# A change to a kernel

A Trainium2 kernel in raw Bass. Each change is traced through the code before it is run; then its result is given, and at the end why.

## The inputs

From the reference program:

~~~python
kernel_name = 'mk_xattn_ffn_d1_seqx_r2_1772a6'
~~~

The reference program's inputs, by name, type and shape:

~~~text
x: float32 [4, 2048, 512]
ctx_1024: float32 [4, 154, 512]
L0_xattn_Wq: float32 [1024, 512]
L0_xattn_Wk: float32 [512, 512]
L0_xattn_Wv: float32 [256, 512]
L0_xattn_Wo: float32 [512, 512]
L0_xattn_lam: float32 []
L0_xattn_g: float32 [512]
L0_ffn_ln1_g: float32 [512]
L0_ffn_ln1_b: float32 [512]
L0_ffn_w1: float32 [2048, 512]
L0_ffn_b1: float32 [2048]
L0_ffn_ln2_g: float32 [2048]
L0_ffn_ln2_b: float32 [2048]
L0_ffn_w2: float32 [512, 2048]
L0_ffn_b2: float32 [512]
~~~

## The kernel

This version passes the check below. Parts that the changes do not touch are left out, as marked.

~~~python
import math
from contextlib import ExitStack
import concourse.bass as bass
from concourse import mybir
F32 = mybir.dt.float32
F16 = mybir.dt.float16
ALU = mybir.AluOpType
ACT = mybir.ActivationFunctionType
AX = mybir.AxisListType
P = 128
D = 512
KD = D // P
BATCH, T, S = 4, 2048, 154
H, KV, DH = 16, 8, 32
HID = 2048
JH = HID // P
TB = 512
TT = TB // P
NBLK = BATCH * T // TB
BLK_PER_BATCH = T // TB
UNITS = 2 * H
KUNITS = 2 * KV
QM = UNITS * DH // P
UPT = P // DH
SR = S - P
SPAD = P + DH
STK = 3 * DH
STKM = STK + 2
MSCALE = 64.0
WSCALE = 256.0
ASCALE = 16.0
PSCALE = 1024.0
VSCALE = 16.0
OSCALE = PSCALE * VSCALE
EPS = 1e-5
LAMBDA_INIT = 0.8 - 0.6 * math.exp(-0.3 * 12)
UPB = 3
TBLK = -(-UNITS // UPB)
NT = TT * TBLK
TSTEP = 4
ORDER = [m for p in range(QM // 2) for m in (p, p + QM // 2)]
STEPS = [(w[0], int(w[1])) for w in (
    "q0 q1 s0 q2 s1 v0 s2 v1 s3 v2 s4 a0 v3 q3 l0 s5 v4 q4 l1 s6 a1 v5 q5 s7 v6 a2 v7 a3").split()]
WFIRST = 13
PROLOGUE = [(w.rstrip("0123456789"), int(w.lstrip("tqmrxys") or 0)) for w in (
    " ".join(f"t{n}" for n in range(18)) + " xs t18 t19 xr t20 t21 xt t22 t23 q0 t24 t25 q1 t26 t27 q2 t28 t29 "
    "q3 t30 t31 q4 ys r0 m0 yr q5 m1 q6 q7 yt m2 m3").split()]
MSHARE = [range(0, 8), range(8, 20), range(20, 32), range(32, NT)]
QLATE = 6
WCHUNK = 4
TFIRST = 1
TLAST = TFIRST + -(-NT // TSTEP) - 1
PAIR = 2 * UPT
QDMA = 3 * UPT * 16
def key_unit(slot):
    u = UPT * ORDER[slot // UPT] + slot % UPT
    return u // H * KV + (u % H) // (H // KV)
def maxima_beside(j):
    first = TSTEP * (j - TFIRST)
    return list(range(max(first, 0), max(min(first + TSTEP, NT), 0)))
def wait(eng, sem, c, per, k):
    if isinstance(c, int) and c * per + k <= 0:
        return
    eng.wait_ge(sem, c * per + k)
def build(nc, x, ctx, wq, wk, wv, wo, lam, g, ln1_g, ln1_b, w1, b1, ln2_g, ln2_b, w2, b2, out):
    x_blk = x.rearrange("b t d -> (b t) d").rearrange("(c s p) d -> c p s d", s=TT, p=P)
    out_blk = out.rearrange("b t d -> (b t) d").rearrange("(c s p) d -> c p s d", s=TT, p=P)
    k_store = nc.dram_tensor("k_store", (STKM, KUNITS, BATCH, SPAD), F16, kind="Internal").ap()
    v_store = nc.dram_tensor("v_store", (BATCH, P, KV * DH + QM // 2 * P), F32, kind="Internal").ap()
    VM = KV * DH
    with ExitStack() as es:
        def sb(name, shape, dt):
            return es.enter_context(nc.sbuf_tensor(name, shape, dt))
        def sem(name):
            return es.enter_context(nc.semaphore(name))
        ps = es.enter_context(nc.psum_tensor("ps", [P, 8, 512], F32))
        B_SREST, B_Q, B_O, B_L = 4, 5, 6, 7
        def value_banks(gi):
            return (B_SREST, TT - 1) if gi == QM - 1 else (B_O, B_L)
        def query_bank(n):
            return B_L if n in (1, QM - 1) else B_Q
        B_H = 4
        wqT_hi, wqT_lo = sb("wqT_hi", [P, KD, 2 * H * DH], F16), sb("wqT_lo", [P, KD, 2 * H * DH], F16)
        woT_hi, woT_lo = sb("woT_hi", [P, KD, D], F16), sb("woT_lo", [P, KD, D], F16)
        w1T, w2T = sb("w1T", [P, KD, HID], F16), sb("w2T", [P, JH, D], F16)
        ident, ident16 = sb("ident", [P, P], F32), sb("ident16", [P, P], F16)
        ones, ones_rest = sb("ones", [P, P], F32), sb("ones_rest", [P, P], F16)
        neghalf = sb("neghalf", [P, TT], F32)
        neglam = sb("neglam", [P, 1], F32)
        vec_src = [(b1, JH), (ln2_g, JH), (ln2_b, JH), (g, KD), (ln1_g, KD), (ln1_b, KD)]
        NV = sum(n for _, n in vec_src)
        vec_cols = sb("vec_cols", [P, NV], F32)
        vec_at = [sum(n for _, n in vec_src[:i]) for i in range(len(vec_src))]
        bias1, g2_col, b2ln_col, g_col, g1_col, b1ln_col = (
            vec_cols[:, at:at + n] for at, (_, n) in zip(vec_at, vec_src))
        wabs, wmean = sb("wabs", [P, 2, WCHUNK], F32), sb("wmean", [P, 2], F32)
        wtotal = sb("wtotal", [P, 2], F32)
        wscale, wstep = sb("wscale", [P, 2], F32), sb("wstep", [P, 2], F32)
        b1ln16 = sb("b1ln16", [P, KD, 2], F16)
        g2_row, out_const = sb("g2_row", [P, D], F32), sb("out_const", [P, D], F32)
        k_max, k_att = sb("k_max", [P, KUNITS, SPAD], F16), sb("k_att", [P, KUNITS, SPAD], F16)
        v_att = sb("v_att", [P, VM + QM // 2 * P], F32)
        stack_raw = sb("stack_raw", [P, UNITS * TB // 2], F32)
        stack = stack_raw[:].bitcast(F16).rearrange("p (u t) -> p u t", u=UNITS)
        ctxT = stack_raw[:, 0:KD * BATCH * S].rearrange("p (k b s) -> p k b s", k=KD, b=BATCH)
        o1 = KD * BATCH * S
        wkT = stack_raw[:, o1:o1 + KD * D].rearrange("p (k n) -> p k n", k=KD)
        wvT = stack_raw[:, o1 + KD * D:o1 + KD * (D + VM)].rearrange("p (k n) -> p k n", k=KD)
        o2 = o1 + KD * (D + VM)
        NSTG = 5
        stage = stack_raw[:, o2:o2 + NSTG * D].rearrange("p (n d) -> p n d", n=NSTG)
        arena = sb("arena", [P, 2 * HID * D // P], F32)
        w1n = arena[:, 0:JH * D].rearrange("p (r d) -> p r d", r=JH)
        w2n = arena[:, JH * D:2 * JH * D].rearrange("p (r h) -> p r h", r=KD)
        cut = [0]
        def part(words):
            cut[0] += words
            assert cut[0] <= 2 * HID * D // P
            return arena[:, cut[0] - words:cut[0]]
        x_in = part(TT * D).rearrange("p (s d) -> p s d", s=TT)
        q32 = part(2 * TB).rearrange("p (b t) -> p b t", b=2)
        xrows16 = part(KD * TB).bitcast(F16).rearrange("p (e k t) -> p e k t", e=2, k=KD)
        xhat = part(TT * D).rearrange("p (s d) -> p s d", s=TT)
        x_res = part(TT * D).rearrange("p (s d) -> p s d", s=TT)
        probs_words = 2 * 5 * TB
        probs_raw = part(probs_words)
        probs = probs_raw.rearrange("p (b n t) -> p b n t", b=2, n=5)
        p16 = sb("p16", [P, 2, 2, TB], F16)
        gelu_t = probs_raw[:, 0:2 * TB].rearrange("p (b t) -> p b t", b=2)
        gsq_t = probs_raw[:, 2 * TB:4 * TB].rearrange("p (b t) -> p b t", b=2)
        gg16 = probs_raw[:, 4 * TB:7 * TB].bitcast(F16).rearrange("p (b e t) -> p b e t", b=3, e=2)
        acc = probs_raw[:, 7 * TB:9 * TB].rearrange("p (e t) -> p e t", e=2)
        negmax = probs_raw[:, 9 * TB:9 * TB + TT * UNITS].rearrange("p (t u) -> p t u", t=TT)
        negmax16 = probs_raw[:, 9 * TB + TT * UNITS:9 * TB + TT * (UNITS + P // 2)].bitcast(F16).rearrange(
            "p (t e u) -> p t e u", t=TT, u=UNITS)
        attn16 = part(KD * TB).bitcast(F16).rearrange("p (e k t) -> p e k t", e=2, k=KD)
        rows16 = sb("rows16", [P, 2, KD, TB], F16)
        q16 = sb("q16", [P, 2, 2, TB], F16)
        q_pair = [rows16[:, 0, :, :].rearrange("p (n e) t -> p n e t", e=2), q16]
        attn_raw = sb("attn_raw", [P, 9 * TB], F32)
        attn = attn_raw[:, 0:2 * TB].rearrange("p (b t) -> p b t", b=2)
        attn_sq = attn_raw[:, 2 * TB:4 * TB].rearrange("p (b t) -> p b t", b=2)
        o_first, l_first, cross_a, cross_b, l_prod = (attn_raw[:, n * TB:(n + 1) * TB] for n in range(4, 9))
        sq_acc = sb("sq_acc", [P, TB], F32)
        negmaxT = sq_acc[0:2 * UNITS, 0:TB // 2].bitcast(F16)
        signs = attn_raw[:, 0:4 * TB].bitcast(F16).rearrange("p (n e t) -> p n e t", n=4, e=2)
        tern = attn_raw[:, 4 * TB:6 * TB].bitcast(F16).rearrange("p (n t) -> p n t", n=4)
        k16 = attn_raw[:, 0:KV * BATCH * SPAD // 2].bitcast(F16).rearrange(
            "p (m e b s) -> p m e b s", m=KUNITS // UPT, e=2, b=BATCH)
        vec_rows = sq_acc[0:NV, 0:P]
        v_new = attn_raw[:, 6 * TB:].rearrange("p (b n) -> p b n", b=2)
        bias_sums = attn_raw[:, TB:TB + 4 * JH].rearrange("p (e j) -> p e j", e=2)
        ln2_rows = attn_raw[0:4, 0:D]
        pick = sq_acc[0:4, P:3 * P].rearrange("p (e n) -> p e n", e=2)
        krows = k_att[0:2]
        ln2_16 = sb("ln2_16", [P, 2, 2, JH], F16)
        stats = sb("stats", [P, 2, TT, 6], F32)
        gate = sb("gate", [P, 1], F32)
        table = sb("table", [P, 2], F32)
        mv = sb("mv", [P, 2, TT, 2], F32)
        var = sb("var", [P, 4, TT], F32)
        rstd = sb("rstd", [P, 4, TT], F32)
        rms_scale = sb("rms_scale", [P, TT], F32)
        mean_g, meansq_g, var_g = sb("mean_g", [P, TT], F32), sb("meansq_g", [P, TT], F32), sb("var_g", [P, TT], F32)
        scale_g, shift_g = sb("scale_g", [P, TT], F32), sb("shift_g", [P, TT], F32)
        s_ident0, s_ident, s_consts = sem("ident_zero"), sem("ident_ready"), sem("consts_ready")
        s_vec, s_vect, s_vecc = sem("vectors_loaded"), sem("vectors_transposed"), sem("vectors_copied")
        s_w = [sem(f"ffn_weights_loaded{n}") for n in range(2 * WCHUNK)]
        s_stage = [sem(f"stage_loaded{n}") for n in range(NSTG)]
        s_tile, s_tile_hi, s_tile_out = sem("tile_transposed"), sem("tile_hi"), sem("tile_out")
        s_gcol = sem("g_scaled")
        s_kv, s_k_hi, s_k_lo = sem("kv_product"), sem("k_hi"), sem("k_lo")
        s_kst, s_vst = sem("k_stored"), [sem("v_stored0"), sem("v_stored1")]
        s_krst, s_vnew = sem("key_rows_stored"), sem("v_new")
        s_krows, s_v0 = sem("key_rows"), sem("v_cleared")
        s_aabs = sem("abs_summed_by_scalar")
        s_abs, s_abssum, s_scale = sem("abs_summed"), sem("abs_total"), sem("scale_step")
        s_sign, s_ternT, s_ternC = sem("sign_ready"), sem("ternary_transposed"), sem("ternary_copied")
        s_tern = [sem("even_ternary_ready"), sem("odd_ternary_ready")]
        s_b1ln, s_l2, s_pick, s_lnrow, s_lncopy, s_spread, s_bias, s_rows = (sem(n) for n in (
            "b1ln_split", "ln2_split", "pick_ready", "ln2_product", "ln2_copied", "ln2_spread", "bias_ready", "rows_ready"))
        s_xin, s_xres, s_kmax, s_katt, s_vatt = (sem(n) for n in (
            "x_in_loaded", "x_res_loaded", "k_max_loaded", "k_att_loaded", "v_att_loaded"))
        s_st1, s_ag1, s_var1, s_rstd1, s_xhat1 = (sem(n) for n in (
            "ln1_stats", "ln1_aggr", "ln1_var", "ln1_rstd", "ln1_rows"))
        s_xt, s_xt_hi, s_xt_lo = sem("x_transposed"), sem("x_hi"), sem("x_lo")
        s_q, s_q_hi, s_q_lo = sem("q_product"), sem("q_hi"), sem("q_lo")
        s_pair_seen = sem("q_pair_seen")
        s_qst = [sem("even_pair_stacked"), sem("odd_pair_stacked")]
        s_t, s_tmax, s_nmhi, s_nmlo, s_nmt, s_nmc, s_nmst = (sem(n) for n in (
            "row_scores", "row_max", "negmax_hi", "negmax_lo", "negmax_transposed", "negmax_copied", "negmax_stacked"))
        s_s, s_p, s_r_hi, s_r_lo, s_pv, s_ol1, s_o2, s_ol2, s_inv, s_att = (sem(n) for n in (
            "scores", "probs", "rest_probs_hi", "rest_probs_lo", "values_done", "first_copied", "second_values_read", "second_read", "inverse_sum", "attn_ready"))
        s_q32, s_y, s_diff = sem("q_copied"), sem("ffn_out_read"), sem("attn_unscaled")
        s_att_hi, s_att_lo, s_sq, s_sqsum = sem("attn_hi"), sem("attn_lo"), sem("attn_square"), sem("attn_square_sum")
        s_rms, s_var2, s_rstd2, s_rsc = sem("rms_sum"), sem("rms_var"), sem("rms_rstd"), sem("rms_scaled")
        s_wo, s_mid, s_st2, s_ag2, s_var3, s_rstd3, s_xhat2 = (sem(n) for n in (
            "out_projected", "mid_ready", "ln2_stats", "ln2_aggr", "ln2_var", "ln2_rstd", "ln2_rows"))
        s_ht, s_ht_hi, s_ht_lo = sem("h_transposed"), sem("h_hi"), sem("h_lo")
        s_f1, s_gelu, s_gsq, s_gg_hi, s_gg_lo, s_acc = (sem(n) for n in (
            "hidden", "gelu", "gelu_square", "gelu_hi", "gelu_lo", "gelu_summed"))
        s_f2, s_sums, s_gln, s_rstd4, s_const, s_out, s_stored = (sem(n) for n in (
            "ffn_out", "gelu_sums", "gelu_ln_step", "gelu_rstd", "const_added", "out_ready", "out_stored"))
        s_gstep, s_gscaled, s_shift = sem("gelu_ln_small_step"), sem("gelu_ln_scaled"), sem("shift_added")
        tiles = [(ctx[b, r:r + n, :], n, "ctx", (b, r)) for b in range(BATCH) for r, n in ((0, P), (P, SR))]
        tiles += [(wk[r * P:(r + 1) * P, :], P, "wk", r) for r in range(D // P)]
        tiles += [(wv[r * P:(r + 1) * P, :], P, "wv", r) for r in range(VM // P)]
        tiles += [(wq[r * P:(r + 1) * P, :], P, "wq", r) for r in range(QM)]
        tiles += [(wo[r * P:(r + 1) * P, :], P, "wo", r) for r in range(KD)]
        N_KV_TILES = 2 * BATCH + D // P + VM // P
        KGRP = [(m, pair) for m in range(KUNITS * DH // P) for pair in range(BATCH // 2)]
        NTERN = 2 * JH
        NVEC = len(vec_src) + 2
        T_WQ, T_WO = N_KV_TILES, N_KV_TILES + QM
        TERN_BANK = (4, 6)
        WLAG = 1
        VEC_AT = N_KV_TILES - 3
        def keys_beside(n):
            return [g for g in range(len(KGRP)) if T_WQ + g // 2 == n]
        def sums_beside(n, odd):
            return [g for g in range(odd, 2 * WCHUNK, 2) if T_WQ + WLAG + g == n]
        def values_beside(n):
            return [b for b in range(BATCH) if T_WQ + len(KGRP) // 2 + b == n]
        def ternary_out(copy, n):
            src = ps[:, TERN_BANK[n % 2], 0:TB // 2].bitcast(F16).rearrange("p (k r) -> p k r", k=KD)
            if n < JH:
                return copy(w1T[:, :, n * P:(n + 1) * P], src)
            r, q = divmod(n - JH, KD)
            return copy(w2T[:, KD * q:KD * q + KD, r * P:(r + 1) * P], src)
        def ffn_piece(g):
            return arena[:, g * JH * D // WCHUNK:(g + 1) * JH * D // WCHUNK]
        def natural(n):
            if n < JH:
                return w1n[:, n, :], 0
            r, q = divmod(n - JH, KD)
            return w2n[:, r, q * D:(q + 1) * D], 1
        block = es.enter_context(nc.Block())
        @block.sync
        def _(sp):
            def store_keys(m):
                sp.wait_ge(s_k_lo, 2 * m + 2)
                for c3, e in enumerate((0, 0, 1)):
                    dst = k_store[DH * c3:DH * c3 + DH, UPT * m:UPT * m + UPT, :, :]
                    sp.dma_start(dst.rearrange("d u b s -> u d (b s)"), k16[:, m, e, :, :].rearrange(
                        "p b s -> p (b s)")).then_inc(s_kst, 16)
# ... lines 246 to 281 left out
            def batch_of(c):
                return c // BLK_PER_BATCH if isinstance(c, int) else sp.snap(c // BLK_PER_BATCH)
            def load_k_max(c, b):
                wait(sp, s_t, c, NT, 0)
                sp.dma_start(k_max[0:STKM], k_store[:, :, b, :]).then_inc(s_kmax, 16)
            def load_kv_att(c, b):
                wait(sp, s_pv, c, QM, 0)
                sp.dma_start(k_att[0:STKM], k_store[:, :, b, :]).then_inc(s_katt, 16)
                sp.dma_start(v_att[:], v_store[b]).then_inc(s_vatt, 16)
            def load_x_in(c):
                wait(sp, s_xt, c, TT, 0)
                sp.dma_start(x_in, x_blk[c]).then_inc(s_xin, 16)
            def load_x_res(c):
                wait(sp, s_stored, c, 16 * TT, 0)
                sp.dma_start(x_res, x_blk[c]).then_inc(s_xres, 16)
            def stack_queries(c, p, before):
                wait(sp, s_q_lo, c, QM, 2 * p + 2)
                if before is not None:
                    sp.sem_inc(s_pair_seen, 1)
                    wait(sp, s_s, before, 2 * QM, 4 * p + 4)
                for i in range(UPT):
                    slots = stack[:, PAIR * p:PAIR * (p + 1), :].rearrange("p (n i) t -> p n i t", n=2)
                    for c3, e in enumerate((0, 1, 0)):
                        sp.dma_start(slots[DH * c3:DH * c3 + DH, :, i, :],
                                     q_pair[p % 2][DH * i:DH * i + DH, :, e, :]).then_inc(s_qst[p % 2], 16)
            def stack_maxima(c):
                wait(sp, s_nmc, c, 1, 1)
                for e in range(2):
                    sp.dma_start(stack[STK + e:STK + e + 1, :, :],
                                 negmaxT[UNITS * e:UNITS * (e + 1), :]).then_inc(s_nmst, 16)
            def store(c):
                for tt in range(TT):
                    wait(sp, s_out, c, TT, tt + 1)
                    sp.dma_start(out_blk[c][:, tt, :], x_res[:, tt, :]).then_inc(s_stored, 16)
            def iteration(i, ahead, ahead2):
# ... lines 317 to 321 left out
                if ahead:
                    for p in range(QLATE // 2):
                        stack_queries(i + 1, p, i)
                load_x_res(i)
                if ahead:
                    for p in range(QLATE // 2, QM // 2):
                        stack_queries(i + 1, p, i)
                    load_kv_att(i + 1, b)
# ... lines 330 to 342 left out
        def _(pool):
            def setup():
                pool.memset(ident[:], 0.0).then_inc(s_ident0, 1)
                pool.wait_ge(s_ident0, 1)
                pool.affine_select(out=ident[:], in_=ident[:], compare_op=ALU.not_equal, fill=1.0, base=0,
                                   pattern=[[-1, P]], channel_multiplier=1).then_inc(s_ident, 1)
                pool.memset(neghalf[:], -0.5).then_inc(s_ident, 1)
                pool.wait_ge(s_ident, 2)
            def power(slot, ready, done, c, parts=1):
                for n in range(parts):
                    cols = slice(n * TT // parts, (n + 1) * TT // parts)
                    wait(pool, ready, c, parts, n + 1)
                    pool.tensor_tensor(rstd[:, slot, cols], var[:, slot, cols], neghalf[:, cols], ALU.pow).then_inc(done, 1)
            def q_lo(c, n):
                wait(pool, s_q_hi, c, QM, n + 1)
                pair = q_pair[n // 2 % 2]
                pool.tensor_tensor(pair[:, n % 2, 1, :], q32[:, n % 2, :], pair[:, n % 2, 0, :],
                                   ALU.subtract).then_inc(s_q_lo, 1)
            def sum_squares(c, mp):
                if mp == 0:
                    return
                wait(pool, s_sq, c, KD, mp + 1)
                if mp == 1:
                    wait(pool, s_rms, c, 1, 0)
                    pool.tensor_tensor(sq_acc[:], attn_sq[:, 0, :], attn_sq[:, 1, :], ALU.add).then_inc(s_sqsum, 1)
                else:
                    wait(pool, s_sqsum, c, KD - 1, mp - 1)
                    pool.tensor_tensor(sq_acc[:], sq_acc[:], attn_sq[:, mp % 2, :], ALU.add).then_inc(s_sqsum, 1)
            def add_constant(c):
                wait(pool, s_xhat2, c, TT, TT)
                for tt in range(TT):
                    ins = pool.tensor_tensor(x_res[:, tt, :], x_res[:, tt, :], out_const[:], ALU.add)
                ins.then_inc(s_const, 1)
            def sum_gelu(c, j):
                wait(pool, s_gsq, c, JH, j + 1)
                if j == 1:
                    wait(pool, s_sums, c, 1, 0)
                    for e, src in ((0, gelu_t), (1, gsq_t)):
                        ins = pool.tensor_tensor(acc[:, e, :], src[:, 0, :], src[:, 1, :], ALU.add)
                else:
                    wait(pool, s_acc, c, JH - 1, j - 1)
                    for e, src in ((0, gelu_t), (1, gsq_t)):
                        ins = pool.tensor_tensor(acc[:, e, :], acc[:, e, :], src[:, j % 2, :], ALU.add)
                ins.then_inc(s_acc, 1)
            def iteration(i, ahead, ahead2):
# ... lines 388 to 395 left out
                if ahead:
                    q_lo(i + 1, QLATE)
                power(2, s_var3, s_rstd3, i, 2)
                if ahead:
                    for n in range(QLATE + 1, QM):
                        q_lo(i + 1, n)
                add_constant(i)
# ... lines 403 to 405 left out
            def ternary(n):
                pool.wait_ge(s_sign, n + 1)
                if n >= 4:
                    pool.wait_ge(s_ternT, n - 3)
                pool.tensor_tensor(tern[:, n % 4, :], signs[:, n % 4, 0, :], signs[:, n % 4, 1, :],
                                   ALU.subtract).then_inc(s_tern[1], 1)
# ... lines 412 to 429 left out
        def _(act):
            def setup():
                act.wait_ge(s_consts, 1)
                for n, (_, rows, kind, at) in enumerate(tiles):
# ... lines 434 to 438 left out
                    elif kind in ("wk", "wv"):
                        dst = wkT if kind == "wk" else wvT
                        act.copy(dst[:, :, at * P:(at + 1) * P], bank).then_inc(s_tile_hi, 1)
                    elif kind == "wq":
                        act.mul(wqT_hi[:, :, at * P:(at + 1) * P], bank, WSCALE).then_inc(s_tile_hi, 1)
                    else:
                        act.wait_ge(s_gcol, 1)
                        for k in range(KD):
# ... lines 447 to 462 left out
            def x_hi(c):
                for tt in range(TT):
                    wait(act, s_xt, c, TT, tt + 1)
                    act.copy(xrows16[:, 0, :, tt * P:(tt + 1) * P],
                             ps[:, tt, :].rearrange("p (k t) -> p k t", k=KD)).then_inc(s_xt_hi, 1)
            def q_hi(c, n):
                p = n // 2
                wait(act, s_q, c, QM, n + 1)
                if n >= 2:
                    wait(act, s_q_lo, c, QM, n - 1)
                if n % 2 == 0:
                    wait(act, s_qst[p % 2], c, QDMA * QM // 4, QDMA * (p // 2))
                if n == 0:
                    wait(act, s_f1, c - 1, JH, 0)
                act.mul(q32[:, n % 2, :], ps[:, query_bank(n), :], 1.0 / WSCALE).then_inc(s_q32, 1)
                wait(act, s_q32, c, QM, n + 1)
                act.copy(q_pair[p % 2][:, n % 2, 0, :], q32[:, n % 2, :]).then_inc(s_q_hi, 1)
            def copy_first(c, gi):
                if gi % 2:
                    return
                wait(act, s_pv, c, QM, gi + 1)
                wait(act, s_ol2, c, KD, gi // 2)
                act.copy(o_first, ps[:, B_O, :])
                act.copy(l_first, ps[:, B_L, :]).then_inc(s_ol1, 1)
            def exponentials(c, gi):
                buf = gi % 2
                wait(act, s_s, c, 2 * QM, 2 * gi + 1)
                if gi >= 2:
                    wait(act, s_pv, c, QM, gi - 1)
                act.activation(probs[:, buf, 0:2, :], ps[:, 0:2, :], ACT.Exp).then_inc(s_p, 1)
                wait(act, s_s, c, 2 * QM, 2 * gi + 2)
                act.activation(probs[:, buf, 2:5, :], ps[:, 2:5, :], ACT.Exp).then_inc(s_p, 1)
                wait(act, s_p, c, 2 * QM, 2 * gi + 2)
                act.mul(p16[:, buf, 0, :], probs[:, buf, 4, :], PSCALE).then_inc(s_r_hi, 1)
            def attn_hi(c, mp):
                wait(act, s_att, c, KD, mp + 1)
                act.mul(attn16[:, 0, mp, :], attn[:, mp % 2, :], ASCALE / OSCALE).then_inc(s_att_hi, 1)
                if mp == 1:
                    wait(act, s_rms, c, 1, 0)
                elif mp >= 2:
                    wait(act, s_sqsum, c, KD - 1, mp - 1)
                act.activation(attn_sq[:, mp % 2, :], attn[:, mp % 2, :], ACT.Square,
                               scale=1.0 / OSCALE).then_inc(s_sq, 1)
            def h_hi(c, ahead):
                wait(act, s_ht, c, 1, 1)
                if ahead:
                    wait(act, s_qst[0], c + 1, QDMA * QM // 4, QDMA * QM // 4)
                for k in range(KD):
                    act.activation(rows16[:, 0, k, :], ps[:, B_H + k, :], ACT.Identity,
                                   scale=g1_col[:, k:k + 1]).then_inc(s_ht_hi, 1)
# ... lines 513 to 525 left out
            def load_table(function):
                act.activation(table[:, 1:2], table[:, 0:1], function)
            def iteration(i, ahead, ahead2):
# ... lines 529 to 537 left out
                if ahead:
                    for n in range(QLATE, QM):
                        q_hi(i + 1, n)
                load_table(ACT.Gelu)
# ... lines 542 to 564 left out
        def _(dve):
            def setup():
# ... lines 567 to 588 left out
                for n, (_, rows, kind, at) in enumerate(tiles):
# ... lines 590 to 612 left out
                    for b in values_beside(n):
# ... lines 614 to 618 left out
                        for e in range(2):
                            if e:
                                dve.wait_ge(s_vnew, 9 * b + 5)
                            for i in range(UPT):
# ... lines 623 to 626 left out
                                if e == 0:
                                    dve.tensor_scalar(hi, src, VSCALE, None, ALU.mult).then_inc(s_vnew, 1)
                                else:
                                    dve.scalar_tensor_tensor(lo, src, VSCALE, hi, ALU.mult, ALU.subtract).then_inc(s_vnew, 1)
                dve.tensor_copy(b1ln16[:, :, 0], b1ln_col).then_inc(s_b1ln, 1)
# ... lines 632 to 664 left out
            def ternary_vectors():
                dve.wait_ge(s_lnrow, 1)
                dve.tensor_copy(ln2_rows, ps[0:4, 0, :]).then_inc(s_lncopy, 1)
                dve.wait_ge(s_bias, 1)
                dve.tensor_copy(bias_sums[:, 0, :], ps[:, 3, 0:2 * JH]).then_inc(s_bias, 1)
                parts = bias_sums[:, 0, :].rearrange("p (j e) -> p j e", e=2)
                dve.wait_ge(s_bias, 2)
                dve.tensor_tensor(bias_sums[:, 1, 0:JH], parts[:, :, 0], parts[:, :, 1], ALU.add).then_inc(s_bias, 1)
                dve.wait_ge(s_bias, 3)
                dve.scalar_tensor_tensor(bias1, bias_sums[:, 1, 0:JH], wstep[:, 0:1], bias1, ALU.mult,
                                         ALU.add).then_inc(s_bias, 1)
                dve.wait_ge(s_spread, 1)
                dve.tensor_copy(g2_row[:], ps[:, 1, :]).then_inc(s_rows, 1)
                dve.scalar_tensor_tensor(out_const[:], ps[:, 2, :], wstep[:, 1:2], out_const[:], ALU.mult,
                                         ALU.add).then_inc(s_rows, 1)
            def ln1_stats(c):
                wait(dve, s_xin, c, 16, 16)
                for tt in range(TT):
                    ins = dve.bn_stats(stats[:, 0, tt, :], x_in[:, tt, :])
                ins.then_inc(s_st1, 1)
                wait(dve, s_st1, c, 1, 1)
                dve.memset(gate[:], 0.0)
                for tt in range(TT):
                    ins = dve.bn_aggr(mv[:, 0, tt, :], stats[:, 0, tt, :])
                ins.then_inc(s_ag1, 1)
                wait(dve, s_ag1, c, 1, 1)
                dve.tensor_scalar(var[:, 0, :], mv[:, 0, :, 1], EPS, None, ALU.add).then_inc(s_var1, 1)
            def ln1_rows(c):
                wait(dve, s_rstd1, c, 1, 1)
                for tt in range(TT):
                    dve.tensor_scalar(x_in[:, tt, :], x_in[:, tt, :], mv[:, 0, tt, 0:1], rstd[:, 0, tt:tt + 1],
                                      ALU.subtract, ALU.mult).then_inc(s_xhat1, 1)
            def x_lo(c):
                for tt in range(TT):
                    wait(dve, s_xt_hi, c, TT, tt + 1)
                    cols = slice(tt * P, (tt + 1) * P)
                    dve.tensor_tensor(xrows16[:, 1, :, cols], ps[:, tt, :].rearrange("p (k t) -> p k t", k=KD),
                                      xrows16[:, 0, :, cols], ALU.subtract).then_inc(s_xt_lo, 1)
            def row_max(c, tb):
                b, tt = divmod(tb, TT)
                u0, u1 = UPB * b, min(UPB * b + UPB, UNITS)
                wait(dve, s_t, c, NT, tb + 1)
                dve.tensor_reduce(negmax[:, tt, u0:u1],
                                  ps[:, B_O + tb % 2, 0:(u1 - u0) * S].rearrange("p (u s) -> p u s", s=S),
                                  AX.X, ALU.max, negate=True).then_inc(s_tmax, 1)
            def split_maxima(c):
                wait(dve, s_tmax, c, NT, NT)
                wait(dve, s_nmt, c, 1, 0)
                dve.memset(negmax16[:, :, 2:, :], 0.0)
                dve.tensor_scalar(negmax16[:, :, 0, :], negmax, 1.0 / MSCALE, None, ALU.mult).then_inc(s_nmhi, 1)
                wait(dve, s_nmhi, c, 1, 1)
                dve.scalar_tensor_tensor(negmax16[:, :, 1, :], negmax, 1.0 / MSCALE, negmax16[:, :, 0, :],
                                         ALU.mult, ALU.subtract).then_inc(s_nmlo, 1)
            def copy_maxima(c):
                wait(dve, s_nmt, c, 1, 1)
                wait(dve, s_nmst, c, 32, 0)
                dve.tensor_copy(negmaxT, ps[0:2 * UNITS, B_O, 0:TB // 2].bitcast(F16)).then_inc(s_nmc, 1)
            def rest_lo(c, gi):
                wait(dve, s_r_hi, c, QM, gi + 1)
                dve.scalar_tensor_tensor(p16[:, gi % 2, 1, :], probs[:, gi % 2, 4, :], PSCALE, p16[:, gi % 2, 0, :],
                                         ALU.mult, ALU.subtract).then_inc(s_r_lo, 1)
            def normalise(c, gi):
                mp = gi // 2
                if gi % 2 == 0:
                    return
                b_o, b_l = value_banks(gi)
                wait(dve, s_ol1, c, KD, mp + 1)
# ... lines 732 to 743 left out
            def attn_lo(c, mp):
                wait(dve, s_att_hi, c, KD, mp + 1)
                dve.scalar_tensor_tensor(attn16[:, 1, mp, :], attn[:, mp % 2, :], ASCALE / OSCALE, attn16[:, 0, mp, :],
                                         ALU.mult, ALU.subtract).then_inc(s_att_lo, 1)
# ... lines 748 to 755 left out
                def mid(half):
                    for tt in (2 * half, 2 * half + 1):
                        wait(dve, s_wo, c, TT, tt + 1)
                        dve.scalar_tensor_tensor(x_res[:, tt, :], ps[:, tt, :], rms_scale[:, tt:tt + 1],
                                                 x_res[:, tt, :], ALU.mult, ALU.add).then_inc(s_mid, 1)
# ... lines 761 to 781 left out
            def h_lo(c):
                for k in range(KD):
                    wait(dve, s_ht_hi, c, KD, k + 1)
                    dve.scalar_tensor_tensor(rows16[:, 1, k, :], ps[:, B_H + k, :], g1_col[:, k:k + 1],
                                             rows16[:, 0, k, :], ALU.mult, ALU.subtract).then_inc(s_ht_lo, 1)
            def gelu_lo(c, j):
                wait(dve, s_gg_hi, c, JH, j + 1)
                dve.scalar_tensor_tensor(gg16[:, j % 3, 1, :], gelu_t[:, j % 2, :], g2_col[:, j:j + 1],
                                         gg16[:, j % 3, 0, :], ALU.mult, ALU.subtract).then_inc(s_gg_lo, 1)
            def finish(c):
                G = 4
# ... lines 793 to 815 left out
            def iteration(i, ahead, ahead2):
                for what, n in STEPS:
# ... lines 818 to 823 left out
                    elif what == "l" and ahead2:
                        (ln1_rows if n else ln1_stats)(i + 2)
                mid_rows(i)
                h_lo(i)
                if ahead2:
                    x_lo(i + 2)
                for j in range(JH):
                    beside = maxima_beside(j) if ahead else []
                    for tb in beside[:TSTEP // 2]:
                        row_max(i + 1, tb)
                    gelu_lo(i, j)
                    for tb in beside[TSTEP // 2:]:
                        row_max(i + 1, tb)
                    if ahead and j == TLAST:
                        split_maxima(i + 1)
                    if ahead and j == TLAST + 1:
                        copy_maxima(i + 1)
                finish(i)
            setup()
            for what, n in PROLOGUE:
                if what == "t":
                    ternary(n)
                elif what in ("xs", "ys"):
                    ln1_stats(0 if what == "xs" else 1)
                elif what in ("xr", "yr"):
                    ln1_rows(0 if what == "xr" else 1)
                elif what in ("xt", "yt"):
                    x_lo(0 if what == "xt" else 1)
                elif what == "r":
                    ternary_vectors()
                elif what == "m":
                    for tb in MSHARE[n]:
                        row_max(0, tb)
            split_maxima(0)
            copy_maxima(0)
            iteration(0, True, True)
            with dve.Fori(1, NBLK - 2) as i:
                iteration(i, True, True)
            iteration(NBLK - 2, True, False)
            iteration(NBLK - 1, False, False)
        @block.tensor
        def _(pe):
            def setup():
                pe.wait_ge(s_ident, 2)
                for n, (_, rows, kind, at) in enumerate(tiles):
                    pe.wait_ge(s_stage[n % NSTG], 16 * (n // NSTG + 1))
                    if n >= 4:
                        pe.wait_ge(s_tile_hi, n - 3)
                        lo_read = sum(t[2] in ("wq", "wo") for t in tiles[:n - 3])
                        if lo_read:
                            pe.wait_ge(s_tile_out, lo_read)
                    for k in range(KD):
                        ins = pe.transpose(ps[:, n % 4, k * P:k * P + rows], stage[0:rows, n % NSTG, k * P:(k + 1) * P],
                                           ident[0:rows, 0:rows])
                    ins.then_inc(s_tile, 1)
                    if n == N_KV_TILES - 1:
                        pe.wait_ge(s_vec, 16 * NVEC)
                        pe.transpose(ps[:, 4, 0:NV], vec_rows, ident[0:NV, 0:NV]).then_inc(s_vect, 1)
                    for g in keys_beside(n):
                        m, pair = KGRP[g]
                        if g == 0:
                            pe.wait_ge(s_tile_hi, T_WQ - VM // P)
                            pe.wait_ge(s_vecc, 1)
                        if g >= 2:
                            pe.wait_ge(s_k_lo, g - 1)
                        for k in range(KD):
                            ins = pe.matmul(ps[:, 4 + g % 2, 0:2 * S], wkT[:, k, m * P:(m + 1) * P],
                                            ctxT[:, k, 2 * pair:2 * pair + 2, :], start=(k == 0), stop=(k == KD - 1))
                        ins.then_inc(s_kv, 1)
                    for b in values_beside(n):
                        if b == 0:
                            pe.wait_ge(s_tile_hi, T_WQ)
                        if b >= 2:
                            pe.wait_ge(s_vnew, 9 * (b - 1))
                        bank = ps[:, 6 + b % 2, :]
                        for k in range(KD):
                            pe.matmul(bank[:, 0:VM], ctxT[:, k, b, 0:P], wvT[:, k, :], start=(k == 0), stop=(k == KD - 1))
                        for i in range(UPT):
                            for k in range(KD):
                                ins = pe.matmul(bank[DH * i:DH * i + SR, VM:2 * VM], ctxT[:, k, b, P:S], wvT[:, k, :],
                                                start=(k == 0), stop=(k == KD - 1))
                        ins.then_inc(s_kv, 1)
                pe.wait_ge(s_abs, WCHUNK)
                pe.wait_ge(s_aabs, WCHUNK)
                pe.wait_ge(s_k_lo, len(KGRP))
                pe.matmul(ps[:, 5, 0:2 * WCHUNK], ones[:], wabs[:].rearrange("p w c -> p (w c)"), start=True,
                          stop=True).then_inc(s_abssum, 1)
                pe.wait_ge(s_consts, 1)
                pe.wait_ge(s_vnew, 9 * BATCH)
                pe.wait_ge(s_tile_hi, len(tiles))
                pe.wait_ge(s_tile_out, sum(t[2] in ("wq", "wo") for t in tiles))
            def ternary(n):
                pe.wait_ge(s_tern[n % 2], n // 2 + 1)
                if n >= 2:
                    pe.wait_ge(s_ternC, n - 1)
                for k in range(KD):
                    ins = pe.transpose(ps[:, TERN_BANK[n % 2], 0:TB // 2].bitcast(F16)[:, k * P:(k + 1) * P],
                                       tern[:, n % 4, k * P:(k + 1) * P], ident16[:])
                ins.then_inc(s_ternT, 1)
            def ternary_vectors():
                pe.wait_ge(s_ternC, NTERN)
                pe.wait_ge(s_xt_lo, TT)
                pe.wait_ge(s_l2, 2)
                for j in range(JH):
                    ins = pe.matmul(ps[0:4, 0, :], ln2_16[:, :, :, j].rearrange("p e h -> p (e h)"), w2T[:, j, :],
                                    start=(j == 0), stop=(j == JH - 1))
                ins.then_inc(s_lnrow, 1)
                pe.wait_ge(s_b1ln, 2)
                for j in range(JH):
                    for k in range(KD):
                        ins = pe.matmul(ps[:, 3, 2 * j:2 * j + 2], w1T[:, k, j * P:(j + 1) * P], b1ln16[:, k, :],
                                        start=(k == 0), stop=(k == KD - 1))
                ins.then_inc(s_bias, 1)
                pe.wait_ge(s_lncopy, 1)
                pe.wait_ge(s_pick, 2)
                for e in range(2):
                    ins = pe.matmul(ps[:, 1 + e, :], pick[:, e, :], ln2_rows, start=True, stop=True)
                ins.then_inc(s_spread, 1)
            def split_product(dst, w_hi, w_lo, r_hi, r_lo, first, last):
                pe.matmul(dst, w_hi, r_hi, start=first, stop=False)
                pe.matmul(dst, w_hi, r_lo, start=False, stop=False)
                return pe.matmul(dst, w_lo, r_hi, start=False, stop=last)
            def x_transposes(c):
                wait(pe, s_xt_lo, c, TT, 0)
                for tt in range(TT):
                    wait(pe, s_xhat1, c, TT, tt + 1)
                    for k in range(KD):
                        ins = pe.transpose(ps[:, tt, k * P:(k + 1) * P], x_in[:, tt, k * P:(k + 1) * P], ident[:])
                    ins.then_inc(s_xt, 1)
            def queries(c, n):
                m = ORDER[n]
                wait(pe, s_xt_lo, c, TT, TT)
                if n == 1:
                    wait(pe, s_tmax, c, NT, 0)
                elif n < QM - 1:
                    wait(pe, s_q32, c, QM, {0: -1, 2: 1}.get(n, n))
                for k in range(KD):
                    cols = slice(m * P, (m + 1) * P)
                    ins = split_product(ps[:, query_bank(n), :], wqT_hi[:, k, cols], wqT_lo[:, k, cols], xrows16[:, 0, k, :],
                                        xrows16[:, 1, k, :], k == 0, k == KD - 1)
                ins.then_inc(s_q, 1)
            def row_scores(c, tb):
                b, tt = divmod(tb, TT)
                u0, u1 = UPB * b, min(UPB * b + UPB, UNITS)
                if tb == 0:
                    wait(pe, s_kmax, c, 16, 16)
                p = (u1 - 1) // PAIR
                if tt == 0 and (b == 0 or p > (u0 - 1) // PAIR):
                    wait(pe, s_qst[p % 2], c, QDMA * QM // 4, QDMA * (p // 2 + 1))
                if tb >= 2:
                    wait(pe, s_tmax, c, NT, tb - 1)
                for w, u in enumerate(range(u0, u1)):
                    ins = pe.matmul(ps[:, B_O + tb % 2, w * S:(w + 1) * S], stack[0:STK, u, tt * P:(tt + 1) * P],
                                    k_max[0:STK, key_unit(u), 0:S], start=True, stop=True)
                ins.then_inc(s_t, 1)
            def transpose_maxima(c):
                wait(pe, s_nmlo, c, 1, 1)
                for tt in range(TT):
                    ins = pe.transpose(ps[:, B_O, 0:TB // 2].bitcast(F16)[:, tt * P:(tt + 1) * P],
                                       negmax16[:, tt, :, :].rearrange("p e u -> p (e u)"), ident16[:])
                ins.then_inc(s_nmt, 1)
            def scores(c, gi):
                if gi == 0:
                    wait(pe, s_nmst, c, 32, 32)
                    wait(pe, s_katt, c, 16, 16)
                else:
                    wait(pe, s_p, c, 2 * QM, 2 * gi)
                for i in range(UPT):
                    u = UPT * gi + i
                    if gi == 0 and not (isinstance(c, int) and c == 0):
                        wait(pe, s_y, c - 1, TT, i + 1)
                    ins = pe.matmul(ps[:, i, :], k_att[0:STKM, key_unit(u), 0:P], stack[0:STKM, u, :], start=True, stop=True)
                    if i == 1:
                        ins.then_inc(s_s, 1)
                for i in range(UPT):
                    u = UPT * gi + i
                    ins = pe.matmul(ps[DH * i:DH * i + DH, B_SREST, :], k_att[0:STKM, key_unit(u), P:SPAD],
                                    stack[0:STKM, u, :], start=True, stop=True)
                ins.then_inc(s_s, 1)
            def values(c, gi, ahead):
                m, buf = ORDER[gi] % (QM // 2), gi % 2
                b_o, b_l = value_banks(gi)
                wait(pe, s_p, c, 2 * QM, 2 * gi + 2)
                if gi == 0:
                    wait(pe, s_vatt, c, 16, 16)
                elif gi % 2 and gi < QM - 1:
                    wait(pe, s_ol1, c, KD, gi // 2 + 1)
                else:
                    wait(pe, s_o2, c, KD, gi // 2)
                for i in range(UPT):
                    kv = (UPT * m + i) // (H // KV)
                    pe.matmul(ps[DH * i:DH * i + DH, b_o, :], v_att[:, kv * DH:(kv + 1) * DH], probs[:, buf, i, :],
                              start=True, stop=False)
                if gi % 2 == 0 and gi > 0:
                    wait(pe, s_ol2, c, KD, gi // 2)
                if gi == 0 and ahead:
                    wait(pe, s_q32, c + 1, QM, 2)
                for i in range(UPT):
                    pe.matmul(ps[DH * i:DH * i + DH, b_l, :], ones[:, 0:DH], probs[:, buf, i, :], start=True, stop=False)
                wait(pe, s_r_lo, c, QM, gi + 1)
                v_hi, v_lo = (v_att[:, VM:].bitcast(F16).rearrange("p (h n) -> p h n", h=2)[:, h, m * P:(m + 1) * P]
                              for h in range(2))
                split_product(ps[:, b_o, :], v_hi, v_lo, p16[:, buf, 0, :], p16[:, buf, 1, :], False, True)
                pe.matmul(ps[:, b_l, :], ones_rest[:], p16[:, buf, 0, :], start=False, stop=False)
                pe.matmul(ps[:, b_l, :], ones_rest[:], p16[:, buf, 1, :], start=False, stop=True).then_inc(s_pv, 1)
            def rms_sums(c):
                wait(pe, s_sqsum, c, KD - 1, KD - 1)
                wait(pe, s_o2, c, KD, KD)
                for tt in range(TT):
                    ins = pe.matmul(ps[:, B_O, tt:tt + 1], sq_acc[:, tt * P:(tt + 1) * P], ones[:, 0:1], start=True, stop=True)
                ins.then_inc(s_rms, 1)
            def out_projection(c, tt, pairs):
                wait(pe, s_att_lo, c, KD, pairs[-1] + 1)
                cols = slice(tt * P, (tt + 1) * P)
                for k in pairs:
                    ins = split_product(ps[:, tt, :], attn16[:, 0, k, cols], attn16[:, 1, k, cols], woT_hi[:, k, :],
                                        woT_lo[:, k, :], k == 0, k == KD - 1)
                if pairs[-1] == KD - 1:
                    ins.then_inc(s_wo, 1)
            def h_transposes(c, ahead):
                if ahead:
                    wait(pe, s_q32, c + 1, QM, QM)
                for tt in range(TT):
                    wait(pe, s_xhat2, c, TT, tt + 1)
                    for k in range(KD):
                        ins = pe.transpose(ps[:, B_H + k, tt * P:(tt + 1) * P], xhat[:, tt, k * P:(k + 1) * P], ident[:])
                ins.then_inc(s_ht, 1)
            def hidden(c, j):
                if j >= 2:
                    wait(pe, s_gelu, c, JH, j - 1)
                for k in range(KD):
                    if j == 0:
                        wait(pe, s_ht_lo, c, KD, k + 1 if k else 2)
                    for e in range(2):
                        ins = pe.matmul(ps[:, B_H + j % 2, :], w1T[:, k, j * P:(j + 1) * P], rows16[:, e, k, :],
                                        start=(k == 0 and e == 0), stop=(k == KD - 1 and e == 1))
                ins.then_inc(s_f1, 1)
            def ffn_out(c, j, ahead2=False):
                wait(pe, s_gg_lo, c, JH, j + 1)
                if j == 0 and ahead2:
                    wait(pe, s_xt_lo, c + 2, TT, TT)
                for tt in range(TT):
                    for e in range(2):
                        ins = pe.matmul(ps[:, tt, :], gg16[:, j % 3, e, tt * P:(tt + 1) * P], w2T[:, j, :],
                                        start=(j == 0 and e == 0), stop=(j == JH - 1 and e == 1))
                ins.then_inc(s_f2, 1)
            def gelu_sums(c):
                wait(pe, s_acc, c, JH - 1, JH - 1)
                for e in range(2):
                    for tt in range(TT):
                        ins = pe.matmul(ps[:, B_H, e * TT + tt:e * TT + tt + 1], acc[:, e, tt * P:(tt + 1) * P],
                                        ones[:, 0:1], start=True, stop=True)
                ins.then_inc(s_sums, 1)
            def iteration(i, ahead, ahead2):
                for what, n in STEPS:
                    if what == "q" and ahead:
                        queries(i + 1, n)
                    elif what == "s":
                        scores(i, n)
                    elif what == "v":
                        values(i, n, ahead)
                for tt in range(TT):
                    if tt == TT - 1:
                        wait(pe, s_ol2, i, KD, KD)
                    out_projection(i, tt, (0, 1, 2))
                out_projection(i, 0, (3,))
                out_projection(i, 1, (3,))
                rms_sums(i)
                out_projection(i, 2, (3,))
                out_projection(i, 3, (3,))
                if ahead:
                    for n in range(QLATE, QM):
                        if n == QM - 1:
                            wait(pe, s_ol2, i, KD, KD)
                        queries(i + 1, n)
                h_transposes(i, ahead)
                if ahead2:
                    wait(pe, s_mid, i, TT, TT)
                    x_transposes(i + 2)
                for j in range(JH):
                    beside = maxima_beside(j) if ahead else []
                    hidden(i, j)
                    for tb in beside[:TSTEP // 2]:
                        row_scores(i + 1, tb)
                    if j >= 2:
                        ffn_out(i, j - 2, ahead2)
                    for tb in beside[TSTEP // 2:]:
                        row_scores(i + 1, tb)
                    if ahead and j == TLAST + 1:
                        transpose_maxima(i + 1)
                ffn_out(i, JH - 2)
                ffn_out(i, JH - 1)
                gelu_sums(i)
            setup()
            for what, n in PROLOGUE:
                if what == "t":
                    ternary(n)
                elif what == "xt":
                    x_transposes(0)
                elif what == "q":
                    if n == 0:
                        pe.wait_ge(s_scale, 1)
                    if n == QM - 1:
                        pe.wait_ge(s_tmax, MSHARE[1][-1] + 1)
                    queries(0, n)
                elif what == "r":
                    ternary_vectors()
                elif what == "m":
                    if n == 2:
                        pe.wait_ge(s_q32, QM)
                    for tb in MSHARE[n]:
                        row_scores(0, tb)
                elif what == "yt":
                    pe.wait_ge(s_bias, 4)
                    pe.wait_ge(s_rows, 2)
                    x_transposes(1)
            transpose_maxima(0)
            iteration(0, True, True)
            with pe.Fori(1, NBLK - 2) as i:
                iteration(i, True, True)
            iteration(NBLK - 2, True, False)
            iteration(NBLK - 1, False, False)
    return nc
_INS = ["x", "ctx_1024", "L0_xattn_Wq", "L0_xattn_Wk", "L0_xattn_Wv", "L0_xattn_Wo", "L0_xattn_lam", "L0_xattn_g",
        "L0_ffn_ln1_g", "L0_ffn_ln1_b", "L0_ffn_w1", "L0_ffn_b1", "L0_ffn_ln2_g", "L0_ffn_ln2_b", "L0_ffn_w2",
        "L0_ffn_b2"]
def kernel(**inputs):
    import numpy as np
    import concourse.bacc as bacc
    from concourse.bass_utils import run_bass_kernel_spmd
    nc = bacc.Bacc("TRN2", target_bir_lowering=False, num_devices=1)
    arrays, args = {}, []
    for name in _INS:
        a = np.ascontiguousarray(inputs[name])
        if a.ndim == 0:
            a = a.reshape(1)
        arrays[f"in_{name}"] = a
        args.append(nc.dram_tensor(f"in_{name}", a.shape, mybir.dt.from_np(a.dtype), kind="ExternalInput").ap())
    out = nc.dram_tensor("out", (BATCH, T, D), F32, kind="ExternalOutput").ap()
    build(nc, *args, out)
    return run_bass_kernel_spmd(nc, [arrays], core_ids=[0]).results[0]["out"]
~~~

## The check

Each version is built for the chip and then run in the instruction-level simulator with its race detector on. The run must end, and the outputs must be finite and agree with the reference within bounds. A version can fail by a data race, a semaphore race, a deadlock, NaN or inf, wrong values, a read of memory that it has not written, or a refusal by the build. The simulator fills memory that was never written with NaN and refuses most reads of bytes that still belong to an earlier tile.

## Change 1, to the kernel above

~~~diff
--- before.py
+++ after.py
@@ -40,13 +40,13 @@
 TSTEP = 4
 ORDER = [m for p in range(QM // 2) for m in (p, p + QM // 2)]
 STEPS = [(w[0], int(w[1])) for w in (
-    "q0 q1 s0 q2 s1 v0 s2 v1 s3 v2 s4 a0 v3 q3 l0 s5 v4 q4 l1 s6 a1 v5 q5 s7 v6 a2 v7 a3").split()]
+    "q0 q1 s0 q2 s1 v0 s2 v1 s3 v2 s4 a0 v3 l0 s5 v4 q3 l1 s6 a1 v5 s7 v6 a2 v7 a3").split()]
 WFIRST = 13
 PROLOGUE = [(w.rstrip("0123456789"), int(w.lstrip("tqmrxys") or 0)) for w in (
     " ".join(f"t{n}" for n in range(18)) + " xs t18 t19 xr t20 t21 xt t22 t23 q0 t24 t25 q1 t26 t27 q2 t28 t29 "
     "q3 t30 t31 q4 ys r0 m0 yr q5 m1 q6 q7 yt m2 m3").split()]
 MSHARE = [range(0, 8), range(8, 20), range(20, 32), range(32, NT)]
-QLATE = 6
+QLATE = 4
 WCHUNK = 4
 TFIRST = 1
 TLAST = TFIRST + -(-NT // TSTEP) - 1
@@ -78,7 +78,7 @@
         def value_banks(gi):
             return (B_SREST, TT - 1) if gi == QM - 1 else (B_O, B_L)
         def query_bank(n):
-            return B_L if n in (1, QM - 1) else B_Q
+            return B_L if n in (1, QM - 3, QM - 1) else B_Q
         B_H = 4
         wqT_hi, wqT_lo = sb("wqT_hi", [P, KD, 2 * H * DH], F16), sb("wqT_lo", [P, KD, 2 * H * DH], F16)
         woT_hi, woT_lo = sb("woT_hi", [P, KD, D], F16), sb("woT_lo", [P, KD, D], F16)
@@ -955,8 +955,8 @@
                 wait(pe, s_xt_lo, c, TT, TT)
                 if n == 1:
                     wait(pe, s_tmax, c, NT, 0)
-                elif n < QM - 1:
-                    wait(pe, s_q32, c, QM, {0: -1, 2: 1}.get(n, n))
+                else:
+                    wait(pe, s_q32, c, QM, {0: -1, 2: 1, 5: 0, 6: 5, 7: 6}.get(n, n))
                 for k in range(KD):
                     cols = slice(m * P, (m + 1) * P)
                     ins = split_product(ps[:, query_bank(n), :], wqT_hi[:, k, cols], wqT_lo[:, k, cols], xrows16[:, 0, k, :],
@@ -1093,7 +1093,7 @@
                 out_projection(i, 3, (3,))
                 if ahead:
                     for n in range(QLATE, QM):
-                        if n == QM - 1:
+                        if n == QLATE + 1:
                             wait(pe, s_ol2, i, KD, KD)
                         queries(i + 1, n)
                 h_transposes(i, ahead)
@@ -1123,12 +1123,16 @@
                 elif what == "q":
                     if n == 0:
                         pe.wait_ge(s_scale, 1)
+                    if n == QM - 3:
+                        pe.wait_ge(s_tmax, MSHARE[0][-1] + 1)
                     if n == QM - 1:
                         pe.wait_ge(s_tmax, MSHARE[1][-1] + 1)
                     queries(0, n)
                 elif what == "r":
                     ternary_vectors()
                 elif what == "m":
+                    if n == 1:
+                        pe.wait_ge(s_q32, QM - 2)
                     if n == 2:
                         pe.wait_ge(s_q32, QM)
                     for tb in MSHARE[n]:
~~~

### Trace

1. The diff, in order.
- `STEPS`: q3 moves from before `l0` to after `v4`; q4 and q5 leave the list.
- `QLATE` 6→4: this affects the late loops on the sync, Pool, Activation and PE queues.
- `query_bank`: n=5 moves from bank 5 to bank 7, so bank 7 holds n=1, 5, 7 (QM = 32·32/128 = 8).
- `queries`: the `s_q32` wait now applies to all n except 1, with the map {0:-1, 2:1, 5:0, 6:5, 7:6}.
- PE iteration: the `s_ol2` wait moves from n=7 to n=5.
- PE prologue: `s_tmax` ≥ 8 before q5, `s_q32` ≥ 6 before m1.

2. Does every query run exactly once on each queue? STEPS now holds q0 to q3, and `range(QLATE, QM)` gives 4 to 7. Pool issues `q_lo(i + 1, QLATE)`, so 4, then `range(QLATE + 1, QM)`, so 5, 6, 7. The sync queue stacks pairs 0, 1 and then 2, 3. PROLOGUE keeps q0 to q7 as it was. The bodies of the STEPS loops on Activation and Pool are left out. The counts agree on all the printed queues.

3. Bank 5 within a block holds n=0, 2, 3, 4, 6.
- n=2 waits for `s_q32` 1 (n=0 copied), n=3 for 3 (n=2 copied), n=4 for 4 (n=3 copied), n=6 for 5 (n=4 copied).
- n=0 waits for c·8−1, which is n=6 of the block before, the last user of bank 5 there.
- With integer c=0, `wait` returns at −1.

`s_q32` has one incrementer, the `act.mul` that reads the bank, so each count means the read has completed. Activation is strict FIFO by the Trainium skill's PSUM page, so the counts come in order of n.

4. Bank 7 within a steady block holds n=1, then the l sums of `values`, then n=5, then n=7.
- n=1 waits for `s_tmax` c·NT, all row maxima of the block before.
- `values(c, 0)` waits for `s_q32` 2 before its first write of bank 7.
- Is bank 7 free for n=5? The last l sum there is gi=6, since gi=7 uses `(B_SREST, TT - 1)`, banks 4 and 3. `copy_first` reads gi=6 and raises `s_ol1` to 4; `normalise(7)` waits for `s_ol1` and is the fourth to raise `s_ol2`. PE waits `wait(pe, s_ol2, i, KD, KD)` before n=5, and also before `out_projection` at tt=3. The body of normalise is partly left out, but n=7 relied on that same count for that same bank, and gi=6 reads are upstream of it.
- n=5's own `s_q32` wait is c·8+0. It adds nothing for this block, and nothing is needed: n=1 was read before `values(c, 0)`.
- n=7 waits for `s_q32` 6, so n=5 has been copied.

5. What follows bank 7? `h_transposes` writes banks 4 to 7 and first waits for `s_q32` 8, so n=6 (bank 5) and n=7 (bank 7) have been read. `row_scores` for tb=1, with no `s_tmax` wait, comes later on PE. While Activation reads bank 7 for n=5, PE writes bank 5 for n=6, so there is no same-bank overlap. `rms_sums` uses bank 6, `mid` reads banks 0 to 3.

6. The prologue: `... q4 ys r0 m0 yr q5 m1 q6 q7 yt m2 m3`.
- m0 runs tb 0..7, with odd tb in bank 7. Before q5, PE waits for `s_tmax` ≥ `MSHARE[0][-1] + 1` = 8, so tb=7 has been reduced.
- m1 runs tb 8..19. tb=9 writes bank 7; `s_q32` ≥ 6 comes first, so n=5 has been copied.
- q6 waits for 5; bank 5 last held q4. q7 waits for tmax 20 and `s_q32` 6. m2 waits for 8.
- m0's tb=1 after q1: q3's wait of 3 already covers the copy of n=1.

Can the new waits block? `row_max` 0..7 on DVE comes before anything of q5. `q_hi(5)` needs `s_q` 6 and `s_q_lo` 4, both earlier than m1. There is no cycle among the printed lines.

7. Does the later placement of q_lo(5) close a cycle? `q_hi(7)` waits for `s_q_lo` c·8+6, thus for q_lo(5), which Pool now runs after `power(2, s_var3, ...)`. `s_var3` needs DVE `mid`, which needs `s_wo`, the rms chain and `x_res`. PE issues all out projections and `rms_sums` before query 4. `load_x_res(i)` now comes after pairs 0 and 1 only; these need q_lo(1), q_lo(3) and `s_s` 4 and 8. Activation's part, `attn_hi`, belongs to the STEPS and so comes before the late q_hi. `q_hi(6)` needs q_lo(4), before `power`. PE's n=7 needs `s_q32` 6, from q_hi(5), which needs q_lo(3). Then `power` passes, q_lo(5) runs, q_hi(7) runs, and `h_transposes` gets its 8. The chain is longer but acyclic; the left-out parts of mid_rows are not guessed at.

8. Pair buffers. `q_hi(4)` waits for pair 0 stacked (192 on `s_qst[0]`), `q_hi(6)` for pair 1 on `s_qst[1]`. Pair 2 lives in rows16, which `h_hi` overwrites after waiting for `s_qst[0]` to reach 384 for block c+1; pair 2's stacking needs q_lo(5) and `s_s` 12, both reached by then. Is it behind something that needs h_hi? On the sync queue only `load_x_res(i)` stands between pair 1 and it, which waits for stores of block i−1. The `q32` halves stay guarded by `s_q_lo` n−1.

9. The reordering q3 after `l0 s5 v4`. Pool now does the ln1 power (if it is on `l`) before q_lo(3). DVE's `ln1_stats(i + 2)` needs `s_xin`; x_in was released by `x_transposes(i + 1)` of the iteration before, so no query gates it. On PE, q3 after v4 sits where q4 sat; Activation waits for `s_q` 4 at the same place, and s5 is before it on both. Late queries still read xrows16 before `x_transposes(i + 2)`, whose `s_xt` gates the rewrite by `x_hi`. PE matmuls complete in order by the Trainium skill's TensorE page.

10. The last trips: iteration 6 has `ahead` true, `ahead2` false, and queries(7, 4..7) run as in the loop; iteration 7 has no queries. No operand's shape or dtype and no allocation changes, so neither space nor legality is in question.

11. Weighing: no fault is found in the printed lines. The riskiest new access is n=5 written to bank 7, closed by `if n == QLATE + 1` with its `s_ol2` wait in the loop, and by `s_tmax` 8 and `s_q32` 6 in the prologue. The remaining risk is a cycle through left-out lines around `power`. The forecast is a pass.

Verdict before the run: it passes the check (chance of passing: 89 in 100).

### Result

The version passed the check. It also gave the right result on a Trainium2 chip.

## Why change 1 passed

A near version failed with a data race:

~~~text
PsumBankConflict: PSUM bank conflict (core 0): Activation READ(ps) and the earlier PE WRITE(ps) both use PSUM bank 7, partitions 0-31, and nothing orders them: the earlier instruction is PE instruction #546 and engine Activation is only synchronized with PE instructions through #540.
Prior Instruction I-4862 :  PE Matmult out=[dt.float32@ps_set+3892:[[4096, 128], [1, 154]]] in=[dt.float16@k_max_set+320:[[2560, 96], [1, 154]], dt.float16@stack_raw_set+4224:[[16384, 96], [1, 128]]] start_tensor_calc=True stop_tensor_calc=True tile_size=(128, 128) tile_position=(0, 0)  update:S[row_scores]++1
[cut]
~~~

From that version to this one:

~~~diff
--- before.py
+++ after.py
@@ -1132,4 +1132,6 @@
                     ternary_vectors()
                 elif what == "m":
+                    if n == 1:
+                        pe.wait_ge(s_q32, QM - 2)
                     if n == 2:
                         pe.wait_ge(s_q32, QM)
~~~

The change puts query n=5 into bank 7, which the prologue's row scores also use: odd tb writes `ps[:, B_O + tb % 2, ...]`, that is `B_L`. After q5 comes m1, tb 8 to 19. Its first bank-7 write, tb=9, waits only for `s_tmax` 8. That concerns m0's reads and was already met before q5. Nothing there shows that Activation has copied n=5.

`if n == 1: pe.wait_ge(s_q32, QM - 2)` closes this: `s_q32` reaches 6 only when the `act.mul` for n=5 has finished reading bank 7.

The near version lacks just these two lines. Its message fits: offset 3892 is 308 past bank 7's start at 3584, so w=2. Stack offset 4224 is u=8, tt=1, hence tb=9, the last matmul of that block, which raises `row_scores`. The Activation read is likely `q_hi(0, 5)`; the message does not print it.

Before the change n=5 sat in bank 5, so m1 needed no such wait. The rule that two engines may not touch one bank and quadrant unordered comes from the message and the Trainium skill's PSUM page. In the loop, bank 7 is free for n=5 because of `s_ol2` reaching 4.

The trace in hindsight. Step 6 decided it: m1's tb=9 writes bank 7 and `s_q32` ≥ 6 comes first. Step 3 calls n=6 "the last user of bank 5 there", but `h_transposes` and the odd-j `hidden` write bank 5 after it; the change leaves their order as it was. Step 10 is false: "iteration 6 has `ahead` true, `ahead2` false" and "iteration 7 has no queries". NBLK is 4·2048/512 = 16, so these are iterations 14 and 15, and the late queries are `queries(15, 4..7)`. The flags it gives are those of the last two calls. Step 4's claim that normalise is "the fourth to raise `s_ol2`", step 7's chain through mid_rows and step 9's Activation and Pool placement rested on left-out lines. The pass, on the simulator and the chip, settles the doubt of a deadlock around `power`.

To carry over. When a product moves to another PSUM bank, check the next writer of that bank in the prologue as well as in the loop: it must be ordered after the read that takes the product out, here by the wait on `s_q32`.
